# A change to a kernel

A Trainium2 kernel in raw Bass. Each change is traced through the code before it is run; then its result is given, and at the end why.

## The inputs

From the reference program:

~~~python
kernel_name = 'mk_seq_preln_d2_jaxref_r8_7530a3'
~~~

The reference program's inputs, by name, type and shape:

~~~text
L0_attn_h: float32 [4, 1024, 128]
L0_attn_Wqvk: float32 [128, 384]
L0_attn_Wo: float32 [128, 128]
L0_ffn_router_w: float32 [128, 8]
L0_ffn_gate_proj: float32 [8, 128, 352]
L0_ffn_up_proj: float32 [8, 128, 352]
L0_ffn_down_proj: float32 [8, 352, 128]
L1_attn_w_q: float32 [128, 128]
L1_attn_w_k: float32 [128, 32]
L1_attn_w_v: float32 [128, 32]
L1_attn_w_o: float32 [128, 128]
L1_attn_g: float32 [128]
L1_ffn_W1: float32 [128, 512]
L1_ffn_b1: float32 [512]
L1_ffn_quantum_phases: float32 [512]
L1_ffn_quantum_weights_real: float32 [512]
L1_ffn_quantum_weights_imag: float32 [512]
L1_ffn_W2: float32 [512, 128]
L1_ffn_b2: float32 [128]
~~~

## The kernel

This version passes the check below. Parts that the changes do not touch are left out, as marked.

~~~python
from contextlib import ExitStack
import numpy as np
# ... lines 3 to 8 stand in the diff
AX = mybir.AxisListType.X
P = 128
B, S, D = 4, 1024, 128
H, HD, KV = 16, 8, 4
T = B * S // P
GT = 4
NG = T // GT
GW = GT * P
# ... lines 17 to 20 left out
LN_EPS = 1e-5
RMS_EPS = float(np.finfo(np.float32).eps)
# ... lines 23 to 31 stand in the diff
TWO_PI = 2.0 * np.pi
C1 = 6.28125
# ... lines 34 to 40 stand in the diff
        self.eng, self.sem, self.start, self.n, self.own_wait = eng, sem, 0, 0, own_wait
    def done(self, ins):
        self.n += 1
        ins.then_inc(self.sem, 1)
        self.eng.wait_ge(self.sem, self.start + self.n)
        if self.own_wait:
            self.eng.nop(nofuse=True)
    def loop(self, turn, each):
        self.first = self.start + self.n
        self.start, self.n = self.first + turn * each, 0
# ... lines 51 to 53 left out
class Heads:
    def __init__(self, causal, letters):
        self.causal = causal
# ... lines 57 to 66 left out
    def keys(self, i):
        return P * (i + 1) if self.causal else S
    def order(self, letters):
        out, count, borrowed = [], dict.fromkeys("abpmsctn", 0), []
        for at, letter in enumerate(letters):
# ... lines 72 to 87 left out
            else:
                kind = {"n": "ON", "s": "MC"}[letter]
# ... lines 90 to 97 left out
EARLY = {
    "tensor": [{1: (0, 0), 3: (0, 1), 6: (0, 2), 8: (0, 3)}, {1: (0, 0), 3: (0, 1), 6: (0, 2), 7: (1, 0), 9: (1, 1)}],
    "vector": [{0: (0, 0), 3: (0, 1), 5: (0, 2), 8: (0, 3)}, {0: (0, 0), 3: (0, 1), 5: (0, 2), 6: (1, 0), 9: (1, 1), 11: (1, 2)}],
# ... lines 101 to 111 stand in the diff
    with ExitStack() as ctx:
        def sb(name, shape, dt=F32):
            return ctx.enter_context(nc.sbuf_tensor(name, shape, dt))
        def sem(name):
            return ctx.enter_context(nc.semaphore(name))
# ... lines 117 to 143 stand in the diff
        wg = sb("wg", [P, E, F0])
        wu = sb("wu", [P, E, F0])
        wd = sb("wd", [P, len(FCH), E, D])
        wq1 = sb("wq1", [P, D])
        wk1 = sb("wk1", [P, KV * HD])
        wv1 = sb("wv1", [P, KV * HD])
# ... lines 150 to 173 left out
        tokens = sb("tokens", [P, GT, D])
        tokens2 = sb("tokens2", [P, GT, D])
# ... lines 176 to 184 stand in the diff
        rb = sb("rb", [P, GT, E])
        rc = sb("rc", [P, GT, E])
# ... lines 187 to 195 left out
        cos_th = sb("cos_th", [P, FC])
        coef = sb("coef", [P, FC])
# ... lines 198 to 203 stand in the diff
            return 2 * (unit % 2)
# ... lines 205 to 218 stand in the diff
            s[l]["parts_written"] = [sem(f"parts_written{l}_{half}") for half in range(2)]
        loaded = [[sem(f"loaded{l}_{k}") for k in range(SLOTS)] for l in range(2)]
        pre = {n: sem("pre_" + n) for n in
               ("attn_staged", "a_turned", "a_ready", "wo_out", "stats", "rstd", "normed", "turned", "h_ready",
                "logits", "shifted", "exped", "ranked", "weights")}
        moe = {n: sem("moe_" + n) for n in ("gate", "up", "silu", "mul", "down", "acc")}
        ff = {n: sem("ff_" + n) for n in
              ("attn_staged", "a_turned", "a_ready", "wo_out", "added", "stats", "rstd", "normed", "turned", "h_ready",
               "hidden", "arg", "hid", "turns", "reduced", "sine", "mixed", "relu", "y_out", "y_ready", "stored")}
        theta = {n: sem("theta_" + n) for n in ("reduced", "sines")}
# ... lines 229 to 235 left out
            (b2r[:, :], b2.rearrange("(a d) -> a d", a=1).broadcast_to([P, D])), (ropeT[:, :], rope),
        ]
# ... lines 238 to 245 stand in the diff
        def _(sp):
            for b in range(B):
                tiles = slice(b * BT, (b + 1) * BT)
                sp.dma_start(x[:, tiles, :], x_dram[:, tiles, :]).then_inc(x_in[b], 16)
            for semaphore in starting:
                sp.sem_inc(semaphore, 1)
            sp.sem_inc(ff["y_out"], FC)
# ... lines 253 to 274 stand in the diff
                for q in range(2):
                    load(0, q)
                sp.wait_ge(sl["v_taken"], NG + AT_ONE)
                for half in range(2):
                    sp.wait_ge(sl["parts_written"][half], 32 * (NG // 2))
                load(0, 2)
                negmax_rows(0, 0)
                def batch(b, final):
                    for q in range(4):
                        g = 4 * b + q
                        if q == 0 or not final:
                            sp.wait_ge(sl["o_turned"], 2 * g + AT_ONE)
                            load(b if q == 0 else b + 1, (q + 3) % 4)
                        if q < 3 or not final:
                            negmax_rows((q + 1) % 4, g + 1)
                with sp.Fori(0, B - 1) as b:
                    batch(b, False)
                batch(B - 1, True)
            with sp.Fori(0, NG) as u:
                sp.wait_ge(ff["y_ready"], u + 1 + AT_ONE)
                sp.dma_start(out_dram[:, bass.ts(u, GT), :], y[:, :, :]).then_inc(ff["stored"], 16)
            sp.wait_ge(ff["stored"], 16 * NG + AT_ONE)
        @block.gpsimd
# ... lines 298 to 317 stand in the diff
                apart(pool)
                own.done(pool.tensor_scalar(rtmp[:, :], mv[:, :, 1], LN_EPS, 1.0, ALU.add, ALU.mult))
                pool.tensor_tensor(rstd[:, :], rtmp[:, :], power[:, :], ALU.pow).then_inc(done, 1)
            def inverse_of_batches():
                for b in range(B):
                    pool.wait_ge(s[0]["stats_ready"], b + 1)
                    apart(pool)
                    tiles = slice(b * BT, (b + 1) * BT)
                    own.done(pool.tensor_scalar(rtmp_b[:, tiles], mv_all[:, tiles, 1], LN_EPS, 1.0, ALU.add, ALU.mult))
                    own.done(pool.tensor_tensor(rstd_all[:, tiles], rtmp_b[:, tiles], power_b[:, :], ALU.pow))
                    pool.sem_inc(rstd_first if b == 0 else s[0]["rstd_ready"], 1)
            def inverse_rms(u):
# ... lines 330 to 338 left out
                own.done(pool.tensor_tensor(rstd_all[:, bass.ts(u, GT)], rms[:, :], rtmp1[:, :], ALU.mult))
                pool.sem_inc(s[1]["rstd_ready"], 1)
            def write_parts(l):
                sl = s[l]
                rows_k = P if l == 0 else KV * HD
                with pool.Fori(0, NG // 2) as v:
                    for half in range(2):
                        u = 2 * v + half
                        pool.wait_ge(sl["split_done"], 2 * u + 2 + AT_ONE)
                        pool.dma_start(q_parts[l][:, :, bass.ts(u, GW)].rearrange("c p n -> p c n"),
# ... lines 349 to 355 stand in the diff
            inverse(pre["stats"], pre["rstd"], 0)
            with pool.Fori(0, NG - 1) as u:
# ... lines 358 to 363 left out
            def turn_counts(u, c):
                pool.wait_ge(ff["arg"], FC * u + c + 1 + AT_ONE)
                apart(pool)
                own.done(pool.tensor_scalar(turns[:, c, :], arg[:, c, :], 1.0, ROUND, ALU.mult, ALU.add))
                pool.tensor_scalar(turns[:, c, :], turns[:, c, :], -ROUND, 1.0,
                                   ALU.add, ALU.mult).then_inc(ff["turns"], 1)
            def add_b2(u):
                pool.wait_ge(ff["stored"], 16 * u + AT_ONE)
# ... lines 372 to 393 left out
        def _(pe):
            def turn(src, bank, done):
                for k in range(GT):
                    last = pe.transpose(ps[:, bank, k * P:(k + 1) * P], src[:, k, :], ident[:, :])
                last.then_inc(done, 1)
            def project(l):
                sl = s[l]
                if l == 0:
                    wq, wv, wk = (wqvk[:, n * D:(n + 1) * D] for n in range(3))
# ... lines 403 to 409 stand in the diff
                def projected(u, half):
                    h, bank = (hT, aT)[half], 4 * half
                    pe.wait_ge(sl["h_ready"], u + 1)
                    if not isinstance(u, int) or u >= 2:
                        pe.wait_ge(read, 2 * u - 2 + AT_ONE)
                        pe.wait_ge(sl["v_taken"], u - 1 + AT_ONE)
                    pe.matmul(ps[:, bank + 1, :], wq, h[:, :], start=True, stop=True).then_inc(sl["q_out"], 1)
                    pe.matmul(ps[0:rk, bank + 2, :], wk, h[:, :], start=True, stop=True).then_inc(sl["k_out"], 1)
# ... lines 418 to 432 left out
                pe.wait_ge(read, 2 * NG - 2 + AT_ONE)
                pe.wait_ge(sl["v_taken"], NG - 1 + AT_ONE)
            def attention(l):
                sl, hd = s[l], LAYERS[l]
                G, nB = hd.G, 4 * hd.G
                rows = HD + 1
# ... lines 439 to 456 stand in the diff
                        if kind == "ON":
                            pe.wait_ge(sl["attn_done"], 2 * g + h + 1 + AT_ONE)
                        else:
                            pe.wait_ge(sl["negmaxT_ready"], g + 2)
                def free(k, g):
# ... lines 462 to 464 left out
                    pe.wait_ge(sl["max_done"], n - 1)
                def pass_b(g, q, m, j):
                    i = 4 * m + j
                    n = nB * g + i
                    h, t = hd.groups[m]
# ... lines 470 to 482 stand in the diff
                    c = hd.cols(m)
                    if t == 0:
                        pe.wait_ge(sl["o_copied"], 2 * g + h + AT_ONE)
                    for j in range(4):
                        n = nB * g + 4 * m + j
                        pe.wait_ge(sl["exp_done"], n + 4)
                        kj = j if l == 0 else 0
                        last = pe.matmul(ps[32 * j:32 * j + rows, PV_BANK, c:HALF],
                                         V[:, q, t, kj * rows:(kj + 1) * rows],
                                         probs[:, (4 * m + j) % PR, c:HALF],
                                         start=(t == 0), stop=(m == hd.last_of_half[h]), skip_group_check=True)
# ... lines 494 to 501 stand in the diff
                    for k in range(4):
                        last = pe.transpose(ps[:, bank, k * P:(k + 1) * P], oT[:, k * P:(k + 1) * P], ident[:, :])
                    last.then_inc(sl["o_turned"], 1)
                def quad_loaded(b, q):
                    pe.wait_ge(loaded[l][q], 16 * QUAD_LOADS * (b + 1))
                quad_loaded(0, 0)
                for n in range(32):
                    pass_a(0, 0, n // 8, n % 8)
                quad_loaded(0, 1)
                for n in range(8):
                    if n == 2:
                        pe.wait_ge(sl["max_done"], 32 + 2)
# ... lines 514 to 516 left out
                    pass_a(1, 1, 0, n)
                def batch(b, final):
# ... lines 519 to 525 stand in the diff
                            elif ev[0] == "A":
                                k = ev[1]
                                if k == 0:
                                    for kind, h in hd.readers[32]:
                                        assert kind == "ON"
                                        pe.wait_ge(sl["attn_done"], 2 * g + h - 1 + AT_ONE)
                                if more_1:
                                    borrowed(k, g)
                                if k < 24 and more_1:
                                    pass_a(g + 1, (q + 1) % 4, 1 + k // 8, k % 8)
                                if k >= 24 and more_2:
                                    if k == 24:
                                        quad_loaded(b + (q >= 2), (q + 2) % 4)
                                    pass_a(g + 2, (q + 2) % 4, 0, k % 8)
                            elif ev[0] == "PV":
                                pv(g, q, ev[1])
                                if final and q == 3 and ev[1] in EARLY["tensor"][l]:
                                    pe.wait_ge(sl["max_done"], 32 * NQ)
                                    (prepare, ff_prepare)[l](*EARLY["tensor"][l][ev[1]], early=True)
                            elif ev[0] == "MT" and more_1:
                                free(ev[2], g)
                                pe.wait_ge(sl["attn_done"], 2 * g + ev[3] + AT_ONE)
                                negmax_turn(g + 1, turn_bank(ev[2]))
                            elif ev[0] == "OT":
                                free(ev[2], g)
# ... lines 551 to 557 stand in the diff
                batch(B - 1, True)
                pe.wait_ge(sl["attn_done"], 2 * NQ + AT_ONE)
            def prepare(u, stage, early=False):
                first, second = (1, 3) if early else (6, 7)
                if stage == 0:
                    pe.wait_ge(pre["attn_staged"], u + 1)
                    pe.wait_ge(pre["h_ready"], u)
                    turn(tokens, first, pre["a_turned"])
# ... lines 566 to 581 left out
            def gate_up(u, e):
                for c, (f, w) in enumerate(FCH):
                    n = 3 * (E * u + e) + c
                    par = (3 * e + c) % 2
# ... lines 586 to 610 left out
            def ff_prepare(u, stage, early=False):
                first, second, third = (1, 3, 1) if early else (0, 1, 7)
# ... lines 613 to 635 left out
            def ff_out(u, c):
                pe.wait_ge(ff["relu"], FC * u + c + 1)
                if c == 0:
                    pe.wait_ge(ff["y_ready"], u + AT_ONE)
# ... lines 640 to 643 left out
            def feed_forward(u, before=True, now=True, following=True, more=True):
# ... lines 645 to 659 left out
                if before:
                    ff_out(u - 1, 2)
# ... lines 662 to 668 stand in the diff
            attention(0)
            with pe.Fori(0, NG - 1) as u:
# ... lines 671 to 675 left out
            with pe.Fori(0, NG - 3) as v:
# ... lines 677 to 681 left out
        def _(act):
            act.dma_start(wqvk[:, :], Wqvk).then_inc(wqvk_in, 16)
            for dst, src in weights:
                act.dma_start(dst, src).then_inc(w_in, 16)
# ... lines 686 to 688 left out
            def project(l):
                sl = s[l]
                nh = H if l == 0 else KV
                rows = (P, P if l == 0 else KV * HD)
                def input_of(u, half):
# ... lines 694 to 697 left out
                    if l == 0:
                        act.activation(h[:, :], ps[:, 4 * half, :], ACT.Copy).then_inc(sl["h_ready"], 1)
# ... lines 700 to 702 left out
                def body(v, half, more):
# ... lines 704 to 706 left out
                    for n in range(2):
                        r = rows[n]
                        if l == 0:
                            act.wait_ge(sl[("q_out", "k_out")[n]], u + 1)
                            src = ps[0:r, 4 * half + 1 + n, :]
# ... lines 712 to 728 stand in the diff
                    input_of(half, half)
                for half in range(2):
                    body(0, half, True)
                with act.Fori(0, NG // 2 - 2) as v:
# ... lines 733 to 736 left out
            def attention(l):
                sl, hd = s[l], LAYERS[l]
                G, nB = hd.G, 4 * hd.G
# ... lines 740 to 747 stand in the diff
                    for q in range(4):
                        g = 4 * b + q
                        for ev in hd.events:
                            if ev[0] == "B":
                                m, j = ev[1], ev[2]
                                n = nB * g + 4 * m + j
                                c = hd.cols(m)
                                act.wait_ge(sl["scoresT"], n + 1)
                                if j == 0:
                                    act.wait_ge(sl["pv_done"], G * g + m + 1)
                                act.activation(probs[:, (4 * m + j) % PR, c:HALF], ps[:, B_BANKS[(4 * m + j) % 3], c:HALF],
                                               ACT.Exp, scale=SCALE).then_inc(sl["exp_done"], 1)
                            elif ev[0] == "OC":
                                act.wait_ge(sl["pv_done"], G * g + hd.last_of_half[ev[1]] + 3)
                                act.activation(oT[:, :], ps[:, PV_BANK, :], ACT.Copy)\
                                    .then_inc(sl["o_copied"], 1)
                            elif ev[0] == "PV" and final and q == 3 and ev[1] in EARLY["scalar"][l]:
                                (prepare, ff_prepare)[l](*EARLY["scalar"][l][ev[1]], early=True)
                            elif ev[0] == "MC" and not (final and q == 3):
                                negmax_copy(g + 1, turn_bank(ev[2]))
# ... lines 768 to 770 left out
            def prepare(u, stage, early=False):
                first = 1 if early else 6
                if stage == 0:
                    act.wait_ge(pre["a_turned"], u + 1)
                    act.activation(aT[:, :], ps[:, first, :], ACT.Copy).then_inc(pre["a_ready"], 1)
                elif stage == 2:
# ... lines 777 to 779 left out
                    act.activation(hT_all[:, bass.ts(u, GW)], ps[:, first, :], ACT.Copy).then_inc(pre["h_ready"], 1)
# ... lines 781 to 783 left out
            def experts(u, more):
                for e in range(E):
                    for c, (f, w) in enumerate(FCH):
                        n = 3 * (E * u + e) + c
                        par = (3 * e + c) % 2
                        act.wait_ge(moe["gate"], n + 1)
                        act.wait_ge(moe["mul"], n + 1)
                        act.activation(gated[0:w, par, :], ps[0:w, par, :], ACT.Silu).then_inc(moe["silu"], 1)
# ... lines 792 to 797 left out
            def ff_prepare(u, stage, early=False):
                first, third = (1, 1) if early else (0, 7)
                if stage == 0:
                    act.wait_ge(ff["a_turned"], u + 1 + AT_ONE)
                    act.activation(aT[:, :], ps[:, first, :], ACT.Copy).then_inc(ff["a_ready"], 1)
# ... lines 803 to 809 stand in the diff
                experts(u, True)
            experts(NG - 1, False)
# ... lines 812 to 845 left out
            with act.Fori(0, NG - 3) as v:
# ... lines 847 to 849 left out
            feed_forward(NG, now=False, following=False, more=False)
        @block.vector
# ... lines 852 to 858 stand in the diff
            def reduce_angle(dst, src):
                own.done(dve.tensor_scalar(tc1[:, :], src, 1.0 / TWO_PI, ROUND, ALU.mult, ALU.add))
                own.done(dve.tensor_scalar(tc1[:, :], tc1[:, :], ROUND, None, ALU.subtract))
                own.done(dve.scalar_tensor_tensor(tc2[:, :], tc1[:, :], -C1, src, ALU.mult, ALU.add))
                own.done(dve.scalar_tensor_tensor(tc2[:, :], tc1[:, :], -C2, tc2[:, :], ALU.mult, ALU.add))
# ... lines 864 to 887 left out
            def normalise(u, rstd_ready, dst, done):
                dve.wait_ge(rstd_ready, u + 1)
# ... lines 890 to 893 left out
            def project(l):
                sl = s[l]
                rows = (P, P if l == 0 else KV * HD)
# ... lines 897 to 907 left out
                def norm(u):
                    if l == 1:
                        dve.wait_ge(sl["rstd_ready"], u + 1 + AT_ONE)
# ... lines 911 to 914 left out
                    for k in range(GT):
                        last = dve.tensor_scalar(tokens[:, k, :], x[:, u * GT + k, :], mv_all[:, u * GT + k, 0:1],
                                                 rstd_all[:, bass.ds(u * GT + k, 1)], ALU.subtract, ALU.mult)
                    last.then_inc(sl["normed"], 1)
                def body(u, half, more):
                    src = [ps[0:rows[n], 4 * half + 1 + n, :] for n in range(2)]
# ... lines 921 to 941 stand in the diff
                norm(0)
                norm(1)
                if l == 0:
                    dve.wait_ge(sl["rstd_ready"], B - 1 + AT_ONE)
                with dve.Fori(0, NG // 2 - 1) as v:
# ... lines 947 to 950 left out
            def attention(l):
                sl, hd = s[l], LAYERS[l]
# ... lines 953 to 971 stand in the diff
                    own.done(dve.reciprocal(rden[:, :, :], o[:, :, :, HD]))
                    dst = attn[:, bass.ds(8 * b + 4 * h, 4), :]
                    dst = dst.rearrange("p k (a c i) -> p k a c i", a=4, c=4)
                    dst = dst[:, :, q, :, :] if l == 0 else dst[:, :, :, q, :]
                    dve.tensor_tensor(dst, o[:, :, :, 0:HD], rden[:, :, :].unsqueeze(3).broadcast_to([P, 4, 4, HD]),
                                      ALU.mult).then_inc(sl["attn_done"], 1)
# ... lines 978 to 982 left out
                def batch(b, final):
                    for q in range(4):
                        g = 4 * b + q
                        more_1, more_2 = not (final and q == 3), not (final and q >= 2)
                        for ev in hd.events:
                            if ev[0] == "A":
                                k = ev[1]
                                if k < 24 and more_1:
                                    row_max(g + 1, 1 + k // 8, k % 8, (q + 1) % 2)
                                if k >= 24 and more_2:
                                    row_max(g + 2, 0, k % 8, q % 2)
                                if k == 23 and more_1:
                                    negmax_split(g + 1, (q + 1) % 2)
                            elif ev[0] == "PV" and final and q == 3 and ev[1] in EARLY["vector"][l]:
                                dve.wait_ge(sl["attn_done"], 2 * 4 + AT_ONE)
# ... lines 998 to 1004 stand in the diff
                own.end_loop(B - 1, per)
                batch(B - 1, True)
            def over_e(a):
                return a.unsqueeze(2).broadcast_to([P, GT, E])
            def prepare(u, stage, early=False):
                second = 3 if early else 7
                if stage == 0:
                    dve.tensor_copy(tokens[:, :, :], attn[:, bass.ts(u, GT), :]).then_inc(pre["attn_staged"], 1)
# ... lines 1013 to 1020 left out
                elif stage == 3:
# ... lines 1022 to 1024 left out
                    dve.tensor_tensor(ra[:, :, :], lg, over_e(r1[:, :]), ALU.subtract).then_inc(pre["shifted"], 1)
# ... lines 1026 to 1046 left out
            def multiply(u, e):
                for c, (f, w) in enumerate(FCH):
                    n = 3 * (E * u + e) + c
                    par = (3 * e + c) % 2
                    if c == 0 and e:
                        dve.wait_ge(moe["down"], E * u + e - 1 + AT_ONE)
# ... lines 1053 to 1056 left out
            def accumulate(u, e):
                n = E * u + e
                dve.wait_ge(moe["down"], n + 1 + AT_ONE)
# ... lines 1060 to 1067 left out
            def statistics_rms(u):
                dve.wait_ge(s[1]["rstd_ready"], u + AT_ONE)
# ... lines 1070 to 1078 left out
                dve.tensor_copy(mv_all[:, bass.ts(u, GT), :], mv1[:, :, :]).then_inc(s[1]["stats_ready"], 1)
# ... lines 1080 to 1096 left out
            def ff_prepare(u, stage, early=False):
                second = 3 if early else 1
                if stage == 0:
                    dve.wait_ge(ff["a_turned"], u + AT_ONE)
                    dve.tensor_copy(tokens[:, :, :], attn[:, bass.ts(u, GT), :]).then_inc(ff["attn_staged"], 1)
# ... lines 1102 to 1113 left out
            dve.wait_ge(s[0]["attn_done"], 2 * NQ + AT_ONE)
# ... lines 1115 to 1123 left out
            dve.wait_ge(s[1]["attn_done"], 2 * NQ + AT_ONE)
# ... lines 1125 to 1164 left out
def rope_table():
# ... lines 1166 to 1170 left out
    return np.ascontiguousarray(np.tile(factor.T, (H, 1)), dtype=np.float32)
# ... lines 1172 to 1187 left out
~~~

## The check

Each version is built for the chip and then run in the instruction-level simulator with its race detector on. The run must end, and the outputs must be finite and agree with the reference within bounds. A version can fail by a data race, a semaphore race, a deadlock, NaN or inf, wrong values, a read of memory that it has not written, or a refusal by the build. The simulator fills memory that was never written with NaN and refuses most reads of bytes that still belong to an earlier tile. The race detector takes semaphore waits and drains, with what follows from them, as order. Queue order serves between TensorE's matmuls and transposes, except in the row-tile case below; on another engine it does not order a compute instruction's write after an earlier compute instruction's read, whatever the distance. It also counts as data races, when nothing orders them, two engines on one PSUM bank and 32-partition quadrant, reads included; two matmuls from different row tiles of one tiling mode into one bank and quadrant; and two Pool instructions in which different Q7 cores both read or both write the same 16 partitions, the cores being counted from each operand's start partition. A wait on an engine's compute instruction covers its earlier compute instructions. Most reads of SBUF or PSUM bytes last written under another tensor's name are refused, padding included.

## Change 1, to the kernel above

~~~diff
--- before.py
+++ after.py
@@ -3,6 +3,7 @@
 import concourse.bass as bass
 from concourse import mybir
 F32 = mybir.dt.float32
+F32R = mybir.dt.float32r
 BF16 = mybir.dt.bfloat16
 ALU = mybir.AluOpType
 ACT = mybir.ActivationFunctionType
@@ -23,9 +24,11 @@
 SCALE = 1.0 / float(np.sqrt(D))
 MASKED = -1e30
 NQ = B * 4
-SPL = 3
-CROSS = SPL * SPL * HD
+SPL = 2
+ROWS = SPL * SPL * HD
+CROSS = ROWS + 1
 KROWS = CROSS + SPL
+LANE = 64
 SLOTS = 4
 PR = 8
 HALF = 512
@@ -34,7 +37,6 @@
 C2 = float(TWO_PI - C1)
 ROUND = 12582912.0
 PI_IN = 3.1415925
-TWO_ONES = float(np.uint32(0x3F803F80).view(np.float32))
 AT_ONE = 1
 class Chain:
     def __init__(self, eng, sem, own_wait=False):
@@ -101,11 +103,11 @@
     "scalar": [{2: (0, 0), 7: (0, 2), 9: (0, 3)}, {2: (0, 0), 7: (0, 1), 8: (1, 0)}],
 }
 LAYERS = [Heads(True, ORDERS[0]), Heads(False, ORDERS[1])]
-QUAD_LOADS = 2 * SPL * SPL + 1
+QUAD_LOADS = 4 * SPL * SPL + 1
 def build(nc, h_in, Wqvk, Wo0, router_w, gate_proj, up_proj, down_proj, w_q, w_k, w_v, w_o, g_rms,
           W1, b1, phases, w_real, w_imag, W2, b2, rope, out):
-    q_parts = [nc.dram_tensor(f"q_parts{l}", (SPL, P, B * S), BF16, kind="Internal").ap() for l in range(2)]
-    k_parts = [nc.dram_tensor(f"k_parts{l}", (SPL, r, B * S), BF16, kind="Internal").ap()
+    q_parts = [nc.dram_tensor(f"q_parts{l}", (SPL, P, B * S), F32, kind="Internal").ap() for l in range(2)]
+    k_parts = [nc.dram_tensor(f"k_parts{l}", (SPL, r, B * S), F32, kind="Internal").ap()
                for l, r in enumerate((P, KV * HD))]
     x_dram = h_in.rearrange("b (t p) d -> p (b t) d", p=P)
     out_dram = out.rearrange("b (t p) d -> p (b t) d", p=P)
@@ -117,27 +119,28 @@
         x = sb("x", [P, T, D])
         attn = sb("attn", [P, T, D])
         v1 = sb("v1", [P, T, H * (HD + 1)])
-        Q = sb("Q", [P, SLOTS, 4, S], BF16)
-        K = sb("K", [P, SLOTS, 4, S], BF16)
+        half_at = (nc.sbuf_base + 31) // 32 * 32
+        spare = sb("spare", [P, SLOTS * 2 * S])
+        spare_k = sb("spare_k", [P, SLOTS * 2 * S])
+        Q = nc.alloc_sbuf_tensor_at("Q", [P, SLOTS, 2, S], F32R, offset=half_at)
+        K = nc.alloc_sbuf_tensor_at("K", [P, SLOTS, 2, S], F32R, offset=half_at + SLOTS * 2 * S * 4)
         V = sb("V", [P, SLOTS, 8, 4 * (HD + 1)])
         probs = sb("probs", [P, PR, HALF])
         oT = sb("oT", [P, HALF])
         rowmax = sb("rowmax", [P, 2, 32])
-        negmax = sb("negmax", [P, SPL, 32], BF16)
-        negrest = sb("negrest", [P, 32])
-        negmaxT = sb("negmaxT", [SPL * 32, P], BF16)
+        negmax_w = sb("negmax_w", [P, P])
+        negmax = negmax_w[:, 0:SPL * 32].rearrange("p (a c n) -> p a c n", a=2, c=SPL)
+        negmaxT = sb("negmaxT", [SPL * 32, P])
         rden = sb("rden", [P, 4, 4])
-        spare = Q[:, :, :, :].rearrange("p s j n -> p (s j n)").bitcast(F32)
         hT_all = spare[:, 0:B * S]
         acts = spare[:, B * S:B * S + 6 * GW].rearrange("p (a c n) -> p a c n", a=2, c=len(FCH))
         gated = spare[:, B * S + 6 * GW:B * S + 8 * GW].rearrange("p (a n) -> p a n", a=2)
         act1 = spare[:, B * S:B * S + FC * GW].rearrange("p (c n) -> p c n", c=FC)
-        spare_k = K[:, :, :, :].rearrange("p s j n -> p (s j n)").bitcast(F32)
         hid, arg, turns = (spare_k[:, n * FC * GW:(n + 1) * FC * GW].rearrange("p (c n) -> p c n", c=FC)
                            for n in range(3))
         ident = sb("ident", [P, P])
-        identb = sb("identb", [P, P], BF16)
-        causal = sb("causal", [P, P], BF16)
+        identb = sb("identb", [P, 2, P], BF16)
+        causal = sb("causal", [P, 2, P], BF16)
         wqvk = sb("wqvk", [P, 3 * D])
         wo0 = sb("wo0", [P, D])
         wr = sb("wr", [P, E])
@@ -176,9 +179,7 @@
         hT = sb("hT", [P, GW])
         aT = sb("aT", [P, GW])
         qk32 = probs[:, 0:2, :]
-        rest = probs[:, 2:4, :]
-        parts = spare[:, B * S:B * S + 2 * SPL * GW].bitcast(BF16)\
-            .rearrange("p (two a c n) -> p two a c n", two=2, a=2, c=SPL)
+        parts = spare[:, B * S:B * S + 4 * SPL * GW].rearrange("p (two a c n) -> p two a c n", two=2, a=2, c=SPL)
         ew = sb("ew", [P, T, E])
         lower = sb("lower", [P, E, E])
         ra = sb("ra", [P, GT, E])
@@ -198,6 +199,10 @@
         argb = sb("argb", [P, FC])
         y = sb("y", [P, GT, D])
         ps = ctx.enter_context(nc.psum_tensor("ps", [P, 8, 512], F32))
+        def column(j, i):
+            return 16 * (j % 2) + 8 * (j // 2) + i
+        def lane(j, rows):
+            return slice(LANE * (j % 2), LANE * (j % 2) + rows)
         def score_a(n):
             return ps[:, 2 * n:2 * n + 2, :].rearrange("p b n -> p (b n)")
         def turn_bank(unit):
@@ -205,14 +210,14 @@
         PV_BANK, B_BANKS = 6, (4, 5, 7)
         x_in = [sem(f"x_in{b}") for b in range(B)]
         wqvk_in, w_in = sem("wqvk_in"), sem("w_in")
-        consts, k_ones = sem("consts"), sem("k_ones")
+        consts, k_ones, pads = sem("consts"), sem("k_ones"), sem("pads")
         rstd_first = sem("rstd_first")
         vec, pool_own = sem("vector_own"), sem("gpsimd_own")
         names = ("normed", "turned", "h_ready", "stats_ready", "rstd_ready", "q_out", "k_out", "v_out",
-                 "qk_sb", "v_taken", "hi_done", "rest_done", "mid_done", "split_done", "scores", "max_done",
+                 "qk_sb", "v_taken", "hi_done", "split_done", "scores", "max_done",
                  "negmax_ready", "negmaxT_psum", "negmaxT_ready", "negmax_rows", "scoresT", "exp_done", "pv_done",
                  "o_copied", "o_turned", "attn_done")
-        from_one = ("rstd_ready", "qk_sb", "v_taken", "rest_done", "split_done", "o_copied", "o_turned",
+        from_one = ("rstd_ready", "qk_sb", "v_taken", "split_done", "o_copied", "o_turned",
                     "attn_done")
         s = [{n: sem(f"{n}{l}") for n in names} for l in range(2)]
         for l in range(2):
@@ -238,8 +243,8 @@
         starting = [s[l][n] for l in range(2) for n in from_one] + [moe["down"]] + \
             [ff[n] for n in ("arg", "y_ready", "a_turned", "stored")]
         block = ctx.enter_context(nc.Block())
-        def ones_rows(a, b):
-            return K[64:96, a:b, :, :].rearrange("p s j n -> p (s j n)").bitcast(F32)
+        def slots(tile, a, b):
+            return tile[:, a * 2 * S:b * 2 * S]
         def apart(eng):
             eng.nop(nofuse=True)
         @block.sync
@@ -253,22 +258,33 @@
             for l in range(2):
                 sl = s[l]
                 def load(b, q):
-                    for a in range(SPL):
-                        heads = q_parts[l][a, :, bass.ts(b, S)].rearrange("(h i) n -> i h n", i=HD)
-                        heads = heads[:, 4 * q:4 * q + 4, :] if l == 0 else heads[:, q:H:KV, :]
-                        for r in range(SPL):
-                            row = (a * SPL + r) * HD
-                            sp.dma_start(Q[row:row + HD, q, :, :], heads).then_inc(loaded[l][q], 16)
-                            keys = k_parts[l][r, :, bass.ts(b, S)].rearrange("(h i) n -> i h n", i=HD)
-                            keys = keys[:, 4 * q:4 * q + 4, :] if l == 0 else keys[:, q:q + 1, :]
-                            sp.dma_start(K[row:row + HD, q, 0:keys.shape[1], :], keys).then_inc(loaded[l][q], 16)
+                    for par in range(2):
+                        for a in range(SPL):
+                            heads = q_parts[l][a, :, bass.ts(b, S)].rearrange("(h i) n -> i h n", i=HD)
+                            heads = heads[:, 4 * q + par:4 * q + 4:2, :] if l == 0 else heads[:, q + KV * par:H:2 * KV, :]
+                            for r in range(SPL):
+                                row = LANE * par + (a * SPL + r) * HD
+                                sp.dma_start(Q[row:row + HD, q, :, :].bitcast(F32), heads).then_inc(loaded[l][q], 16)
+                                keys = k_parts[l][r, :, bass.ts(b, S)].rearrange("(h i) n -> i h n", i=HD)
+                                keys = keys[:, 4 * q + par:4 * q + 4:2, :] if l == 0 else keys[:, q:q + 1, :]
+                                sp.dma_start(K[row:row + HD, q, 0:keys.shape[1], :].bitcast(F32), keys)\
+                                    .then_inc(loaded[l][q], 16)
                     w = (HD + 1) * (4 if l == 0 else 1)
                     sp.dma_start(V[:, q, :, 0:w], v1[:, bass.ts(b, 8), w * q:w * q + w]).then_inc(loaded[l][q], 16)
                 def negmax_rows(q, g):
                     sp.wait_ge(sl["negmaxT_ready"], g + 1)
-                    sp.dma_start(Q[CROSS:KROWS, q, :, :].rearrange("c j (i n) -> c (j i) n", n=P),
-                                 negmaxT[:, :]).then_inc(sl["negmax_rows"], 16)
-                sp.wait_ge(k_ones, 2)
+                    for par in range(2):
+                        rows = Q[LANE * par + CROSS:LANE * par + KROWS, q, :, :].bitcast(F32)
+                        sp.dma_start(rows.rearrange("c j (i n) -> c (j i) n", n=P),
+                                     negmaxT[32 * par:32 * par + 32, :]).then_inc(sl["negmax_rows"], 16)
+                if l == 0:
+                    sp.wait_ge(k_ones, 3)
+                    for par in range(2):
+                        row = LANE * par + ROWS
+                        for a in (0, 2):
+                            sp.dma_start(slots(spare_k, a, a + 2)[row:row + 1, :], slots(spare, 0, 2)[row:row + 1, :])\
+                                .then_inc(pads, 16)
+                    sp.wait_ge(pads, 64)
                 sp.wait_ge(sl["v_taken"], 2 + AT_ONE)
                 for half in range(2):
                     sp.wait_ge(sl["parts_written"][half], 32)
@@ -298,20 +314,24 @@
         def _(pool):
             own = Chain(pool, pool_own, own_wait=True)
             own.done(pool.memset(ident[:, :], 0.0))
-            own.done(pool.memset(identb[:, :], 0.0))
-            own.done(pool.memset(causal[:, :], 0.0))
+            own.done(pool.memset(negmax_w[:, :], 0.0))
+            own.done(pool.memset(identb[:, :, :], 0.0))
+            own.done(pool.memset(causal[:, :, :], 0.0))
             own.done(pool.memset(lower[:, :, :], 0.0))
             own.done(pool.memset(power[:, :], -0.5))
             own.done(pool.memset(power_b[:, :], -0.5))
-            for m in (ident, identb):
-                pool.affine_select(out=m[:, :], in_=m[:, :], compare_op=ALU.not_equal, fill=1.0, base=0,
-                                   pattern=[[-1, P]], channel_multiplier=1).then_inc(consts, 1)
-            pool.affine_select(out=causal[:, :], in_=causal[:, :], compare_op=ALU.is_ge, fill=MASKED, base=0,
-                               pattern=[[-1, P]], channel_multiplier=1).then_inc(consts, 1)
+            own.done(pool.affine_select(out=ident[:, :], in_=ident[:, :], compare_op=ALU.not_equal, fill=1.0, base=0,
+                                        pattern=[[-1, P]], channel_multiplier=1))
+            for par in range(2):
+                rows = slice(LANE * par, LANE * par + LANE)
+                own.done(pool.affine_select(out=identb[rows, :, :], in_=identb[rows, :, :], compare_op=ALU.not_equal,
+                                            fill=1.0, base=0, pattern=[[LANE, 2], [-1, P]], channel_multiplier=1))
+                own.done(pool.affine_select(out=causal[rows, :, :], in_=causal[rows, :, :], compare_op=ALU.is_ge,
+                                            fill=MASKED, base=0, pattern=[[LANE, 2], [-1, P]], channel_multiplier=1))
             pool.affine_select(out=lower[:, :, :], in_=lower[:, :, :], compare_op=ALU.is_ge, fill=1.0, base=0,
                                pattern=[[-1, E], [1, E]], channel_multiplier=0).then_inc(consts, 1)
             pool.memset(v1[:, :, HD::HD + 1], 1.0).then_inc(consts, 1)
-            pool.wait_ge(consts, 5)
+            pool.wait_ge(consts, 2)
             apart(pool)
             def inverse(ready, done, u):
                 pool.wait_ge(ready, u + 1)
@@ -349,7 +369,7 @@
                                        parts[:, half, 0, :, :]).then_inc(sl["parts_written"][half], 16)
                         pool.dma_start(k_parts[l][:, :, bass.ts(u, GW)].rearrange("c p n -> p c n"),
                                        parts[0:rows_k, half, 1, :, :]).then_inc(sl["parts_written"][half], 16)
-            own.done(pool.memset(ones_rows(0, 2), TWO_ONES))
+            own.done(pool.memset(slots(spare_k, 0, 2), 1.0))
             pool.sem_inc(k_ones, 1)
             inverse_of_batches()
             write_parts(0)
@@ -403,7 +423,7 @@
                     rk, wd_v = P, D
                 else:
                     wq, wk, wv, rk, wd_v = wq1[:, :], wk1[:, :], wv1[:, :], KV * HD, KV * HD
-                read = sl["rest_done"] if l == 0 else sl["qk_sb"]
+                read = sl["split_done"] if l == 0 else sl["qk_sb"]
                 def turned(u, half):
                     pe.wait_ge(sl["normed"], u + 1)
                     turn(tokens, 4 * half, sl["turned"])
@@ -439,18 +459,19 @@
                 def pass_a(quad, slot, j, i):
                     n = 32 * quad + 8 * j + i
                     buf = score_a(i % 2)
-                    kj = j if l == 0 else 0
+                    kj = j // 2 if l == 0 else 0
                     if not isinstance(n, int) or n >= 2:
                         pe.wait_ge(sl["max_done"], n - 1)
                     w = hd.keys(i)
                     for c in range(0, w, 512):
                         e = min(c + 512, w)
                         diag = hd.causal and e == w
-                        last = pe.matmul(buf[:, c:e], Q[0:CROSS, slot, j, i * P:(i + 1) * P],
-                                         K[0:CROSS, slot, kj, c:e], start=True, stop=not diag)
+                        last = pe.matmul(buf[:, c:e], Q[lane(j, CROSS), slot, j // 2, i * P:(i + 1) * P],
+                                         K[lane(j, CROSS), slot, kj, c:e], start=True, stop=not diag)
                         if diag:
-                            last = pe.matmul(buf[:, w - P:w], identb[:, :], causal[:, :],
-                                             start=False, stop=True)
+                            for part in range(2):
+                                last = pe.matmul(buf[:, w - P:w], identb[lane(j, LANE), part, :],
+                                                 causal[lane(j, LANE), part, :], start=False, stop=part == 1)
                     last.then_inc(sl["scores"], 1)
                 def borrowed(k, g):
                     for kind, h in hd.readers[k]:
@@ -470,13 +491,15 @@
                     c = hd.cols(m)
                     bank = B_BANKS[i % 3]
                     pe.wait_ge(sl["exp_done"], n + 1 if i or nB % 3 == 0 else n + 3)
-                    kj = j if l == 0 else 0
+                    kj = j // 2 if l == 0 else 0
                     diag = hd.diagonal(m)
-                    last = pe.matmul(ps[:, bank, c:HALF], K[0:KROWS, q, kj, t * P:(t + 1) * P],
-                                     Q[0:KROWS, q, j, h * HALF + c:(h + 1) * HALF], start=True, stop=not diag)
+                    last = pe.matmul(ps[:, bank, c:HALF], K[lane(j, KROWS), q, kj, t * P:(t + 1) * P],
+                                     Q[lane(j, KROWS), q, j // 2, h * HALF + c:(h + 1) * HALF],
+                                     start=True, stop=not diag)
                     if diag:
-                        last = pe.matmul(ps[:, bank, c:c + P], causal[:, :], identb[:, :],
-                                         start=False, stop=True)
+                        for part in range(2):
+                            last = pe.matmul(ps[:, bank, c:c + P], causal[lane(j, LANE), part, :],
+                                             identb[lane(j, LANE), part, :], start=False, stop=part == 1)
                     last.then_inc(sl["scoresT"], 1)
                 def pv(g, q, m):
                     h, t = hd.groups[m]
@@ -494,8 +517,7 @@
                     last.then_inc(sl["pv_done"], 1)
                 def negmax_turn(g, bank):
                     pe.wait_ge(sl["negmax_ready"], g + 1)
-                    pe.transpose(ps[0:SPL * 32, bank, 0:P // 2].bitcast(BF16),
-                                 negmax[:, :, :].rearrange("p c n -> p (c n)"), identb[:, :])\
+                    pe.transpose(ps[:, bank, 0:P], negmax_w[:, :], ident[:, :])\
                         .then_inc(sl["negmaxT_psum"], 1)
                 def out_turn(g, h, bank):
                     pe.wait_ge(sl["o_copied"], 2 * g + h + 1 + AT_ONE)
@@ -519,7 +541,7 @@
                     for q in range(4):
                         g = 4 * b + q
                         more_1, more_2 = not (final and q == 3), not (final and q >= 2)
-                        pe.wait_ge(sl["negmax_rows"], 16 * (g + 1))
+                        pe.wait_ge(sl["negmax_rows"], 32 * (g + 1))
                         for ev in hd.events:
                             if ev[0] == "B":
                                 pass_b(g, q, ev[1], ev[2])
@@ -551,7 +573,7 @@
                                 pe.wait_ge(sl["attn_done"], 2 * g + ev[1] + AT_ONE)
                                 pe.wait_ge(sl["negmaxT_ready"], g + 1 + (ev[3] if more_1 else 0))
                                 out_turn(g, ev[1], turn_bank(ev[2]))
-                pe.wait_ge(sl["rest_done"] if l == 0 else sl["qk_sb"], 2 * NG + AT_ONE)
+                pe.wait_ge(sl["split_done"] if l == 0 else sl["qk_sb"], 2 * NG + AT_ONE)
                 pe.wait_ge(sl["v_taken"], NG + AT_ONE)
                 with pe.Fori(0, B - 1) as b:
                     batch(b, False)
@@ -662,7 +684,7 @@
                     ff_out(u - 1, 3)
                 if now:
                     ff_out(u, 0)
-            pe.wait_ge(consts, 5)
+            pe.wait_ge(consts, 2)
             pe.wait_ge(wqvk_in, 16)
             project(0)
             pe.wait_ge(w_in, 16 * len(weights))
@@ -712,17 +734,13 @@
                         else:
                             act.wait_ge(sl["qk_sb"], 2 * u + n + 1 + AT_ONE)
                             src = qk32[0:r, n, :]
-                        act.activation(parts[0:r, half, n, 0, :], src, ACT.Copy).then_inc(sl["hi_done"], 1)
+                        act.activation(parts[0:r, half, n, 0, :].bitcast(F32R), src, ACT.Copy)\
+                            .then_inc(sl["hi_done"], 1)
                     act.wait_ge(sl["v_out"], u + 1)
                     act.activation(v1[:, bass.ts(u, GT), 0:nh * (HD + 1)]
                                    .rearrange("p t (h i) -> p t h i", i=HD + 1)[:, :, :, 0:HD],
                                    ps[:, 4 * half + 3, 0:GT * nh * HD].rearrange("p (t h i) -> p t h i", t=GT, i=HD),
                                    ACT.Copy).then_inc(sl["v_taken"], 1)
-                    for n in range(2):
-                        r = rows[n]
-                        act.wait_ge(sl["rest_done"], 2 * u + n + 1 + AT_ONE)
-                        act.activation(parts[0:r, half, n, 1, :], rest[0:r, n, :], ACT.Copy)\
-                            .then_inc(sl["mid_done"], 1)
                     if more:
                         input_of(u + 2, half)
                 for half in range(2):
@@ -740,8 +758,8 @@
                 def negmax_copy(g, bank):
                     act.wait_ge(sl["negmaxT_psum"], g + 1)
                     if not isinstance(g, int) or g > 0:
-                        act.wait_ge(sl["negmax_rows"], 16 * g)
-                    act.activation(negmaxT[:, :], ps[0:SPL * 32, bank, 0:P // 2].bitcast(BF16),
+                        act.wait_ge(sl["negmax_rows"], 32 * g)
+                    act.activation(negmaxT[:, :], ps[0:SPL * 32, bank, 0:P],
                                    ACT.Copy).then_inc(sl["negmaxT_ready"], 1)
                 negmax_copy(0, turn_bank(1))
                 def batch(b, final):
@@ -803,7 +821,8 @@
                 else:
                     act.wait_ge(ff["turned"], u + 1)
                     act.activation(hT_all[:, bass.ts(u, GW)], ps[:, third, :], ACT.Copy).then_inc(ff["h_ready"], 1)
-            act.wait_ge(consts, 5)
+            act.wait_ge(consts, 2)
+            act.wait_ge(ff["stored"], AT_ONE)
             project(0)
             attention(0)
             with act.Fori(0, NG - 1) as u:
@@ -852,7 +871,8 @@
         def _(dve):
             own = Chain(dve, vec)
             dve.sem_inc(moe["mul"], 2)
-            dve.memset(ones_rows(2, 4), TWO_ONES).then_inc(k_ones, 1)
+            dve.memset(slots(spare_k, 2, 4), 1.0).then_inc(k_ones, 1)
+            dve.memset(slots(spare, 0, 2), 0.0).then_inc(k_ones, 1)
             dve.sem_inc(moe["acc"], 2)
             for l in range(2):
                 dve.sem_inc(s[l]["pv_done"], 2)
@@ -921,21 +941,16 @@
                     if l == 1:
                         for n, out_sem in enumerate(("q_out", "k_out")):
                             dve.wait_ge(sl[out_sem], u + 1)
-                            dve.wait_ge(sl["rest_done"], 2 * u + AT_ONE)
+                            dve.wait_ge(sl["split_done"], 2 * u + AT_ONE)
                             dve.tensor_tensor(qk32[0:rows[n], n, :], src[n], ropeT[0:rows[n], half * GW:(half + 1) * GW],
                                               ALU.mult).then_inc(sl["qk_sb"], 1)
                             src[n] = qk32[0:rows[n], n, :]
                     if more:
                         norm(u + 2)
-                    dve.wait_ge(sl["split_done"], 2 * u + AT_ONE)
                     for n in range(2):
                         dve.wait_ge(sl["hi_done"], 2 * u + n + 1)
-                        dve.tensor_tensor(rest[0:rows[n], n, :], src[n], parts[0:rows[n], half, n, 0, :], ALU.subtract)\
-                            .then_inc(sl["rest_done"], 1)
-                    for n in range(2):
-                        dve.wait_ge(sl["mid_done"], 2 * u + n + 1)
-                        dve.tensor_tensor(parts[0:rows[n], half, n, 2, :], rest[0:rows[n], n, :],
-                                          parts[0:rows[n], half, n, 1, :], ALU.subtract).then_inc(sl["split_done"], 1)
+                        dve.tensor_tensor(parts[0:rows[n], half, n, 1, :], src[n], parts[0:rows[n], half, n, 0, :],
+                                          ALU.subtract).then_inc(sl["split_done"], 1)
                 if l == 0:
                     for b in range(B):
                         statistics_of_batch(b)
@@ -953,19 +968,16 @@
                 def row_max(quad, j, i, par):
                     n = 32 * quad + 8 * j + i
                     dve.wait_ge(sl["scores"], n + 1)
-                    dve.tensor_reduce(rowmax[:, par, 8 * j + i:8 * j + i + 1], score_a(i % 2)[:, 0:hd.keys(i)],
+                    dve.tensor_reduce(rowmax[:, par, column(j, i):column(j, i) + 1], score_a(i % 2)[:, 0:hd.keys(i)],
                                       AX, ALU.max).then_inc(sl["max_done"], 1)
                 def negmax_split(g, par):
                     dve.wait_ge(sl["max_done"], 32 * g + 32)
                     if not isinstance(g, int) or g > 0:
                         dve.wait_ge(sl["negmaxT_psum"], g)
-                    mx = rowmax[:, par, :]
-                    own.done(dve.tensor_scalar(negmax[:, 0, :], mx, -1.0, None, ALU.mult))
-                    own.done(dve.scalar_tensor_tensor(negrest[:, :], mx, -1.0, negmax[:, 0, :],
-                                                      ALU.mult, ALU.subtract))
-                    own.done(dve.tensor_copy(negmax[:, 1, :], negrest[:, :]))
-                    dve.tensor_tensor(negmax[:, 2, :], negrest[:, :], negmax[:, 1, :], ALU.subtract)\
-                        .then_inc(sl["negmax_ready"], 1)
+                    mx = rowmax[:, par, :].rearrange("p (a n) -> p a n", a=2)
+                    own.done(dve.tensor_scalar(negmax[:, :, 0, :].bitcast(F32R), mx, -1.0, None, ALU.mult))
+                    dve.scalar_tensor_tensor(negmax[:, :, 1, :], mx, -1.0, negmax[:, :, 0, :],
+                                             ALU.mult, ALU.subtract).then_inc(sl["negmax_ready"], 1)
                 def normalise_out(g, b, q, h, bank):
                     dve.wait_ge(sl["o_turned"], 2 * g + h + 1 + AT_ONE)
                     o = ps[:, bank, :].rearrange("p (k j c) -> p k j c", k=4, c=32)
@@ -998,7 +1010,7 @@
                                 (prepare, ff_prepare)[l](*EARLY["vector"][l][ev[1]], early=True)
                             elif ev[0] == "ON":
                                 normalise_out(g, b, q, ev[1], turn_bank(ev[2]))
-                per = 4 * (3 + 2)
+                per = 4 * (1 + 2)
                 with dve.Fori(0, B - 1) as b:
                     own.loop(b, per)
                     batch(b, False)
~~~

### Trace

1. The hunks, in order.
   - Constants: `F32R` is added. `SPL` goes 3 to 2, so `ROWS` = 32, `CROSS` = 33, `KROWS` = 35, `LANE` = 64. `TWO_ONES` goes.
   - `QUAD_LOADS` becomes 17. `q_parts` and `k_parts` become F32.
   - SBUF: `spare` and `spare_k` become tensors of their own. `Q` and `K` become F32R tensors placed at `half_at` over them. `negmax_w` is new, `negrest` goes, `negmaxT` is F32 with 64 rows, `identb` and `causal` gain a dim of 2.
   - `parts` is F32 with two pieces, and `rest` goes. `column` and `lane` are new.
   - Semaphores: `pads` is added, `rest_done` and `mid_done` go.
   - Sync: `load` runs per `par`, `negmax_rows` uses two DMAs, and pad DMAs are added.
   - Pool: the constants are chained and `consts` ends at 2.
   - PE: row lanes, two-part diagonals and an F32 `negmax_turn`.
   - ACT and DVE: two-piece split, new waits, new memsets, `per` = 12.

2. Space. Old Q was 4·4·1024·2 = 32768 bytes per partition. New `spare` is 8192·4 = 32768 bytes, and `spare_k` is the same. Q and K overlay them, so these pairs do not grow. `parts` covers words 4096 to 4096 + 4·2·512 = 8192, exactly the end of `spare`. `hT_all` covers words 0 to 4095. Growth elsewhere is below 2 KiB.

3. Load counts. Per `load` there are 2 `par` × 2 `a` × 2 `r` × 2 DMAs = 16, plus one for V, giving 17 = `QUAD_LOADS`. For `par` = 1, `a` = 1, `r` = 1 the first row is 64 + 24 = 88 and the last is 95, so data fills partitions 0-31 and 64-95. `heads[:, 4 * q + par:4 * q + 4:2, :]` gives two heads, matching the dim of 2 in Q. For layer 1, `q + KV * par:H:2 * KV` gives heads q and q+8, or q+4 and q+12. This matches j = par + 2·(j // 2).

4. Negmax layout. `column(3, 7)` = 16 + 8 + 7 = 31. The split makes 2 × 2 × 16 = 64 columns, index 32·par + 16·c + 8·(j//2) + i. After the transpose, rows 32·par to 32·par+31 go to `c (j i) n` = 2 × 16 × 128. Both DMAs increment, so the waits of 32·(g+1) and 32·g fit. `negmax_w` columns 64-127 are zero from Pool, and PE waits `consts` 2 on an instruction after that memset. Does DVE write `negmax` before the memset ends? It waits `max_done` 32 first, which needs PE scores and so `consts`. That closes.

5. Constants. The affine value for a lane is k + 64·part − n in both lanes, so part 0 holds rows 0-63 of the identity and part 1 rows 64-127. Two contractions of 64 sum to the whole mask. Each select on `ident`, `identb` and `causal` is chained by `own.done`.

6. Split phase. `hi_done` rises after each ACT write; DVE waits 2u+n+1, then writes piece 1 and increments `split_done`. Pool waits 2u+2+1. In layer 1 the `qk32` write at u waits `split_done` 2u+1, so both earlier subtractions, and through `hi_done` the ACT copies, have ended. In layer 0 PE at u = 2 waits 2·2−2+1 = 3, which is u = 0 complete. ACT's wait before reusing `parts` lies in left-out lines. The waits on `mid_done` go, and those of PE and DVE on `rest_done` become waits on `split_done`.

7. Row tiles. Lane 0 reads partitions from 0, lane 1 from 64. Do two lanes meet in one bank? At j = 0, i = 7 the buffer is banks 2-3; j = 1, i = 0 uses banks 0-1, last used at i = 6. `pe.wait_ge(sl["max_done"], n - 1)` with n = 8 needs 7 maxima, so i = 6 has been read. In `pass_b`, `exp_done` with n+1, raised by `exp_done` starting values not printed, plays the same part on three banks. All parts of one diagonal share the lane of their main matmul. No collision appears.

8. Chain count. `negmax_split` now has one `own.done` (the scalar negation), and `normalise_out` has one, run twice per g. That is 3 per g and 12 per batch, equal to `per`.

9. Pad rows. The reads are `Q[lane(j, CROSS), slot, j // 2, ...]`: partitions 0-32 and 64-96. Loads fill only 32 of each 33. Who writes partitions 32 and 96?
   - For Q: `dve.memset(slots(spare, 0, 2), 0.0)`, words 0-4095 of `spare`, which is slots 0 and 1. In slots 2 and 3 the bytes come from `parts`, also a view of `spare`.
   - For K: `memset(slots(spare_k, ...), 1.0)` and then the `pads` DMAs, which put zeros at rows 32 and 96 of `spare_k`.
   - K rows 33-34 and 97-98, read by `pass_b`, hold 1.0 from the same `spare_k` memsets.
   Order is sound: `k_ones` reaches 3, the pads reach 64, and only then do loads start, on whose semaphore PE waits. Values are sound too: K's zero row cancels whatever finite value Q's pad row holds.

10. The names, though. Formerly `spare = Q[:, :, :, :]....bitcast(F32)` and `ones_rows` was a view of `K`, so every write was under the tensor that PE read. Now `spare = sb("spare", ...)` and `Q = nc.alloc_sbuf_tensor_at("Q", ...)` are separate tensors over the same bytes. Does a later write under the name Q cover partition 32 before the first read? `load` writes `Q[row:row + HD, ...]` with rows at most 31 in the lane. `negmax_rows` starts at `CROSS` = 33. None covers 32. For K nothing past row 31 of a lane is ever written under the name K.

11. First trip. After `quad_loaded(0, 0)`, `pass_a(0, 0, 0, 0)` issues a matmul on `Q[0:33, 0, 0, 0:128]` and `K[0:33, 0, 0, 0:128]`. Partition 32 of Q was last written as `spare` and partition 32 of K as `spare_k`. The check refuses most reads of bytes last written under another tensor's name. This happens on every schedule, on the first score matmul. Even without the pad row, `pass_b` would meet it at K rows 33-34.

12. Remaining places. ACT writes piece 0 as F32R so the hi part is rounded; the DMAs use F32 views on both sides, so nothing casts on SP. Whether the builder demands a rounding producer for an F32R operand loaded by DMA is not visible, and the Trainium skill does not say; this leaves a smaller build risk. `act.wait_ge(ff["stored"], AT_ONE)` is met by Sync's starting increment.

13. Weighing. Counts, layouts and orders close. The certain fault is the aliased read: pad rows and ones rows written as `spare` and `spare_k`, read as `Q` and `K`, met at the first score matmul of layer 0. A refusal at build over F32R producers is possible but unsupported by a printed line. The forecast is a refused read of bytes that belong to another tensor.

Verdict before the run: it reads memory that it has not written, or goes out of bounds (chance of passing: 17 in 100).

### Result

The version read memory that it had not written, or went out of bounds.

~~~text
RuntimeError: Attempt to read data for sbuf tensor Q_49 (id: 11) accessed memory that's potentially conflicting with
  - spare (line 116, 
~~~

## Trying a fix

Steps 9 to 11 found it. The message's reader `Q_49` is `Q`, and `spare`, line 116, is the last writer of pad row 32; the text is cut there. `K` rows 32 to 34, written as `spare_k`, need the same cure: DMA writes under the names read.

~~~diff
--- before.py
+++ after.py
@@ -104,5 +104,5 @@
 }
 LAYERS = [Heads(True, ORDERS[0]), Heads(False, ORDERS[1])]
-QUAD_LOADS = 4 * SPL * SPL + 1
+QUAD_LOADS = 4 * SPL * SPL + 3
 def build(nc, h_in, Wqvk, Wo0, router_w, gate_proj, up_proj, down_proj, w_q, w_k, w_v, w_o, g_rms,
           W1, b1, phases, w_real, w_imag, W2, b2, rope, out):
@@ -260,4 +260,7 @@
                 def load(b, q):
                     for par in range(2):
+                        pad = LANE * par + ROWS
+                        sp.dma_start(Q[pad:pad + 1, q, :, :].bitcast(F32), K[pad:pad + 1, q, :, :].bitcast(F32))\
+                            .then_inc(loaded[l][q], 16)
                         for a in range(SPL):
                             heads = q_parts[l][a, :, bass.ts(b, S)].rearrange("(h i) n -> i h n", i=HD)
@@ -283,7 +286,11 @@
                         row = LANE * par + ROWS
                         for a in (0, 2):
-                            sp.dma_start(slots(spare_k, a, a + 2)[row:row + 1, :], slots(spare, 0, 2)[row:row + 1, :])\
+                            zeros = K[row:row + 1, a:a + 2, :, :].bitcast(F32)
+                            sp.dma_start(zeros.rearrange("p s j n -> p (s j n)"), slots(spare, 0, 2)[row:row + 1, :])\
                                 .then_inc(pads, 16)
-                    sp.wait_ge(pads, 64)
+                            ones = K[row + 1:row + 1 + SPL, a:a + 2, :, :].bitcast(F32)
+                            sp.dma_start(ones.rearrange("p s j n -> p (s j n)"),
+                                         slots(spare_k, a, a + 2)[LANE * par:LANE * par + SPL, :]).then_inc(pads, 16)
+                    sp.wait_ge(pads, 128)
                 sp.wait_ge(sl["v_taken"], 2 + AT_ONE)
                 for half in range(2):
~~~

Every row of a lane that PE reads is now written as `Q` or `K`. The Q pad is renewed by each load, so layer 1 also finds it after `hT_all` and `parts` used the bytes. Two more loads make `QUAD_LOADS` 19; eight pad DMAs make 128. No space is added. Left-out users of `spare_k` before layer 1, and faults hidden behind the first read, remain the risk; passing is somewhat likelier than not. Chance of passing: 64 in 100.

The patched version passed the check.

The run confirms that the writes under `Q` and `K` satisfy the check, with counts of 19 and 128; the patched version was not run on a chip. It only quiets the check: the same kinds of bytes reach the matmuls under other names, zeros in the `K` pad rows and ones in the rows after them, while the `Q` pad bytes, finite before, are now zeros. It keeps the overlay and the row lanes. It costs two more small DMAs in every load, where the first load of each slot in a layer would do. The `K` edits passed only together with the rest. The message names no row, so 32 comes from the code. Line 116 is no write either: by the diff's line numbers it is the `return` inside `sb`, where `spare` is allocated, so the writers too come from the code.

## Why change 1 failed

The deciding rule is the check's: most reads of bytes last written under another tensor's name are refused, padding included. What the values need was already in the bytes; what was missing was a write of them under the reader's name. Before the change `spare` was a view of `Q`, and `ones_rows` a view of `K`, so each write carried the name that PE read.

By the code, a chip would in layer 0 read `K` zeros against finite `Q` pad bytes, ordered by `k_ones` and `pads` and, for the `parts` bytes in slots 2 and 3, by `parts_written`, so only the checker objects there, provided `half_at` matches where `spare` was put (not run on a chip).

The trace in hindsight. Steps 9 to 11 decided it and hold: 2 × 2 × 8 = 32 loaded rows in a lane against `CROSS` = 33. That the first score matmul is the reader remains likely, since the message names no instruction. The `K` half of the finding is not shown by the message, but the repair rewrites it too. Step 12's doubt about F32R operands loaded through F32 DMA views is settled for the build and simulator: the patched version keeps those loads and passes. Step 2 took the overlay at `half_at` as exact, which rests on unseen allocator behaviour; the patched version keeps that placement and passes. Step 6 left ACT's reuse of `parts`, and step 7 the starting value of `exp_done`, to left-out lines.

To carry over. When a view of one tensor becomes a second tensor over the same bytes, list every row the consumer reads, padding and constant rows included, and find a write of each under the consumer's own name. Where the bytes are reused under the other name in between, the write must be made again.
